# A change to a kernel

A Trainium2 kernel in raw Bass. Each change is traced through the code before it is run; then its result is given, and at the end why.

## The inputs

From the reference program:

~~~python
kernel_name = 'mk_perceiver_d1_seqx_r2_e246e9'
~~~

The reference program's inputs, by name, type and shape:

~~~text
x: float32 [8, 64, 512]
ctx_1024: float32 [8, 1601, 512]
L0_xattn_Wq: float32 [512, 512]
L0_xattn_bq: float32 [512]
L0_xattn_Wk: float32 [512, 512]
L0_xattn_bk: float32 [512]
L0_xattn_Wv: float32 [512, 512]
L0_xattn_bv: float32 [512]
L0_xattn_Wo: float32 [512, 512]
L0_xattn_bo: float32 [512]
L0_attn_Wk: float32 [512, 64]
L0_attn_Wv: float32 [512, 64]
L0_attn_Wq: float32 [8, 512, 64]
L0_attn_Wp: float32 [512, 512]
L0_attn_bp: float32 [512]
L0_ffn_rW: float32 [512, 8]
L0_ffn_rb: float32 [8]
L0_ffn_W1: float32 [8, 512, 2048]
L0_ffn_b1: float32 [8, 2048]
L0_ffn_W2: float32 [8, 2048, 512]
L0_ffn_b2: float32 [8, 512]
L0_ffn_sW1: float32 [2, 512, 2048]
L0_ffn_sb1: float32 [2, 2048]
L0_ffn_sW2: float32 [2, 2048, 512]
L0_ffn_sb2: float32 [2, 512]
~~~

## The kernel

This version passes the check below. Parts that the changes do not touch are left out, as marked.

~~~python
from contextlib import ExitStack
import concourse.bass as bass
from concourse import mybir
F32 = mybir.dt.float32
F32R = mybir.dt.float32r
BF16 = mybir.dt.bfloat16
U32 = mybir.dt.uint32
I32 = mybir.dt.int32
ALU = mybir.AluOpType
ACT = mybir.ActivationFunctionType
AX = mybir.AxisListType
P = 128
D = 512
# ... lines 14 to 18 left out
WID = 322
# ... lines 20 to 29 left out
NBLK = 15
# ... lines 31 to 41 left out
def width(i):
    return PARTS[i % NPT][1]
# ... lines 44 to 100 left out
def build(nc, x, ctx0, ctx1, ctx2, ctx3, ctx4, ctx5, wq, bq, wk, bk, wv, bv, wo, bo, ak, av, aq, ap_, abp, rw, rb,
# ... lines 102 to 104 left out
    with st:
        def sb(name, shape, dt=F32):
            return st.enter_context(nc.sbuf_tensor(name, shape, dt))
        bank = [st.enter_context(nc.psum_tensor(f"bank{i}", [P, 512], F32)) for i in range(4)]
        po = st.enter_context(nc.psum_tensor("po", [P, 2048], F32))
        bank += [po[:, 512 * i:512 * i + 512] for i in range(4)]
        ident = sb("ident", [P, P])
        mask = sb("mask", [P, 64])
        iota8 = sb("iota8", [P, 8])
# ... lines 114 to 123 left out
        bkt = sb("bkt", [P, 4])
        bvt = sb("bvt", [P, 4, 64])
        bot = sb("bot", [P, D])
        bpt = sb("bpt", [P, D])
        rbt = sb("rbt", [P, 8])
        rwt = sb("rwt", [P, 4, 8])
        b1s = sb("b1s", [P, 2, 16])
# ... lines 131 to 137 stand in the diff
        xa = sb("xa", [P, D])
        xaT = sb("xaT", [P, 4, P])
        sm = sb("sm", [P, D])
        K2 = sb("K2", [P, 2, P])
        V2 = sb("V2", [P, P])
# ... lines 143 to 159 left out
        base = sb("base", [P, 8])
# ... lines 161 to 165 left out
        blank = sb("blank", [P, NBLK, 3])
        toki = sb("toki", [P, 4], I32)
        tab = sb("tab", [P, NBLK, 3])
        tabi = sb("tabi", [P, 2, NBLK], U32)
# ... lines 170 to 174 left out
        iotai = xa[:, 0:264].bitcast(I32)
        wT = pT[0:10, :]
        b1r = K2[:, :, :].rearrange("p a k -> p (a k)")[:, 0:16 * NBLK].rearrange("p (k j) -> p k j", j=16)
        part1 = ExitStack()
        def sb1(name, shape, dt=F32):
            return part1.enter_context(nc.sbuf_tensor(name, shape, dt))
        wkh = sb1("wkh", [P, 4, D], F32R)
        wkl = sb1("wkl", [P, 4, D], F32R)
        wvh = sb1("wvh", [P, 4, D], F32R)
        wvl = sb1("wvl", [P, 4, D], F32R)
        cxh = sb1("cxh", [P, 2, 4, WID], F32R)
        cxl = sb1("cxl", [P, 2, 4, WID], F32R)
        ctxt = sb1("ctxt", [P, 4 * WID])
        kh = sb1("kh", [P, 2, 4, WID], F32R)
        kl = sb1("kl", [P, 2, 4, WID], F32R)
# ... lines 190 to 199 left out
        wkt = tt[:, :, :].rearrange("p a (c n) -> p (a c) n", c=2)
# ... lines 201 to 229 left out
        xg = xT[:, 2:4, :].rearrange("p a (t k) -> p a t k", t=4)
        iotaw = xT[:, 0, :].bitcast(I32)
        yr = xT[:, 0:2, :]
        second = (sm, xa, bot, bpt)
        xrows = nc.dram_tensor("xrows", (4 * P, D), F32, kind="Internal").ap()
# ... lines 235 to 246 stand in the diff
        ).split()
        s = {n: st.enter_context(nc.semaphore(n)) for n in names}
        ring_in = [st.enter_context(nc.semaphore(f"ring{i}_in")) for i in range(NR)]
        b1_in = [st.enter_context(nc.semaphore(f"b1_{k}_in")) for k in range(NBLK)]
        pj = [bank[0], bank[1]]
        uses = projections()
        use = {u: n for n, u in enumerate(uses)}
        scb = (bank[2], bank[3])
# ... lines 255 to 258 left out
            return 32 + 8 * k + 4 * kind + q
        def unit_split(m):
            return m if m < 32 else unit_routed(*divmod(m - 32, 4), 1)
        def slot(n):
# ... lines 263 to 268 stand in the diff
        def v_lo(n, kn):
            return bass.AP(tensor=va, offset=2 * D * (n % VR) + 32, ap=[[2 * D * VR, kn], [480, 2], [64, 8], [1, 32]])
        def v_read(n, kn):
            return pj[use["v", n] % 2][0:kn, :].rearrange("p (x e d) -> p e x d", x=8, e=2)
# ... lines 273 to 276 left out
        def gathered_rows(h, l, lo):
            j, e_ = divmod(h, 2)
            r0 = 64 * j + 32 * (1 - e_ if lo else e_)
            a = po[r0:r0 + 32, 1024 * e_:1024 * e_ + 1024].rearrange("p (g c) -> p g c", g=4)
            return a[:, :, 128 * j + 64 * l:128 * j + 64 * l + 64]
        def ctx_views(i):
            n, u = width(i), i % 2
            return (ctxt[:, 0:4 * n].rearrange("p (c k) -> p c k", c=4), cxh[:, u, :, 0:n], cxl[:, u, :, 0:n])
        def sync(e):
# ... lines 286 to 293 stand in the diff
            e.dma_start(wqt[:], wq).then_inc(s["wq_in"], 16)
            for dst, src in ((bqt[:], bq), (bvt[:], bv), (bot[:], bo), (bpt[:], abp), (rbt[:], rb), (rwt[:], rw),
                             (b1s[:, 0, :], b1[8]), (b1s[:, 1, :], b1[9]), (b2t[:], b2), (akt[:], ak), (avt[:], av)):
                e.dma_start(dst, src).then_inc(s["small_in"], 16)
# ... lines 298 to 306 stand in the diff
            load_ctx(2)
            e.wait_ge(s["q_pe"], 4)
            e.dma_start(wot[:], wo).then_inc(s["wo_in"], 16)
            for n in range(NCH):
                for i in range(3, NPART):
                    if first(i - 2) - 2 == n:
# ... lines 313 to 318 stand in the diff
                                ).then_inc(s["yz_in"], 16)
                t = tile(n, 0)
                if t is not None:
                    e.wait_ge(s["wo_pe"], t + 1)
                    e.dma_start(wqt[:], aq).then_inc(s["aq_in"], 16)
                t = tile(n, 3)
                if t is not None:
                    e.wait_ge(s["q2_pe"], t + 1)
                    e.dma_start(wqt[:], ap_).then_inc(s["ap_in"], 16)
                t = tile(n, 11)
                if t is not None:
                    e.wait_ge(s["pr_pe"], t + 1)
                    e.dma_start(wot[:], wo).then_inc(s["wo_in"], 16)
# ... lines 332 to 348 left out
            e.wait_ge(s["k_pe"], 4 * NPART)
# ... lines 350 to 360 left out
            for n in range(8, 32):
                if n == 23:
                    store_rows(3)
                if n == 13:
                    e.wait_ge(s["wo_pe"], 4)
                    e.dma_start(wqt[:], aq).then_inc(s["aq_in"], 16)
                if n == 16:
                    e.wait_ge(s["q2_pe"], 4)
                    e.dma_start(wqt[:], ap_).then_inc(s["ap_in"], 16)
# ... lines 370 to 372 left out
            blocks = e.value_load(kint[0:1, 15:16], min_val=0, max_val=NBLK)
# ... lines 374 to 381 left out
            def load_rest(k):
                if k < NBLK:
# ... lines 384 to 388 left out
            e.wait_ge(s["even_out"], 16 * ((NDIR + 1) // 2))
            e.wait_ge(s["odd_out"], 16 * (NDIR // 2))
            e.dma_start(xn[:], yrows[0:4 * P, :].rearrange("(t p) c -> p t c", p=P)).then_inc(s["y_in"], 16)
            for t in range(4):
                e.dma_start(second[t][:], yrows[4 * P + P * t:5 * P + P * t, :]).then_inc(s["y_in"], 16)
            load_rest(NE)
            for t in range(4):
                e.wait_ge(s["sum_dve"], t + 1)
                e.dma_start(out[t], xres[:, t, :]).then_inc(s["out_in"], 16)
            e.wait_ge(s["out_in"], 64)
        def pool(e):
            e.memset(ident[:], 0.0).then_inc(s["const_pool"], 1)
            e.wait_ge(s["const_pool"], 1)
            e.affine_select(out=ident[:], in_=ident[:], compare_op=ALU.not_equal, fill=1.0, base=0,
                            pattern=[[-1, P]], channel_multiplier=1).then_inc(s["const_pool"], 1)
            e.wait_ge(s["const_pool"], 2)
            e.memset(mask[:], 0.0).then_inc(s["mask_pool"], 1)
            e.wait_ge(s["mask_pool"], 1)
            e.affine_select(out=mask[0:64, :], in_=mask[0:64, :], compare_op=ALU.is_ge, fill=-1e30, base=0,
                            pattern=[[-1, 64]], channel_multiplier=1).then_inc(s["mask_pool"], 1)
            e.wait_ge(s["mask_pool"], 2)
# ... lines 410 to 432 stand in the diff
            e.wait_ge(s["qz_pool"], 2)
            e.memset(sel[:], 0.0).then_inc(s["sel_pool"], 1)
            for h in range(4):
                e.wait_ge(s["sel_pool"], h + 1)
                e.memset(sel[:, h, 32 * h:32 * h + 32], 1.0).then_inc(s["sel_pool"], 1)
            def context_lo(i):
                src, hi, lo = ctx_views(i)
                e.wait_ge(s["ch_act"], i + 1)
                e.tensor_tensor(lo, src, hi.bitcast(F32), ALU.subtract).then_inc(s["cl_pool"], 1)
            def sums(n):
                kn, w, y = chunk(n)[2], n % 2, (n // PER) % 2
                e.wait_ge(s["sl_dve"], 2 * n + 2)
# ... lines 445 to 470 left out
            e.iota(iotaw, pattern=[[1, D]], base=0, channel_multiplier=0).then_inc(s["wide_pool"], 1)
            e.wait_ge(s["rt_dve"], RT_PAY)
            e.wait_ge(s["zero_in"], 16)
            for n_ in range(2):
                for t in range(4):
                    e.indirect_dma_start(table, bass.IndirectOffsetOnAxis(ap=gsi[:, n_, t:t + 1], axis=0),
                                         pay[:, n_, t, :], None).then_inc(s["table_in"], 16)
            e.wait_ge(s["table_in"], 128)
            e.dma_start(tab[:], table.rearrange("(k p) c -> p k c", p=P)).then_inc(s["tab_in"], 16)
            blocks = e.value_load(kint[0:1, 15:16], min_val=0, max_val=NBLK)
            def fetch(k):
                if k == 0:
                    e.wait_ge(s["rt_dve"], RT_TAB)
                    e.wait_ge(s["rows_in"], 64)
                    e.wait_ge(s["pr_pe"], 4)
                elif k >= 2:
                    e.wait_ge(s["tg_pe"], k - 1)
                e.indirect_dma_start(xr[:, k % 2, :], None, xrows,
                                     bass.IndirectOffsetOnAxis(ap=tabi[:, 0, k:k + 1], axis=0)).then_inc(s[("even_in", "odd_in")[k % 2]], 16)
            def fetch_rest(k):
                if k < NBLK:
# ... lines 492 to 494 left out
            def store(k):
                e.wait_ge(s["yh_act"], k + 1)
                if k == 0:
                    e.wait_ge(s["yz_in"], 16)
                e.indirect_dma_start(yrows, bass.IndirectOffsetOnAxis(ap=tabi[:, 1, k:k + 1], axis=0), yr[:, k % 2, :],
                                     None).then_inc(s[("even_out", "odd_out")[k % 2]], 16)
# ... lines 501 to 503 left out
                store(k)
                if k + 3 <= NE:
                    fetch(k + 3)
            fetch_rest(NE + 1)
# ... lines 508 to 530 stand in the diff
                                     start=(c == 0 and x_ == 0), stop=(c == 3 and x_ == 2))
                m.then_inc(s["k_pe"], 1)
            def values(n):
                i, k, kn = chunk(n)
                u = i % 2
                dst = take("v", n)
                if n == 0:
                    e.wait_ge(s["wvl_dve"], 1)
                for c in range(4):
                    for x_, (a, b) in enumerate(three):
                        m = e.matmul(dst[0:kn, :], (cxh, cxl)[a][:, u, c, k * P:k * P + kn], (wvh, wvl)[b][:, c, :],
                                     start=(c == 0 and x_ == 0), stop=(c == 3 and x_ == 2))
                m.then_inc(s["v_pe"], 1)
            def scores(n):
# ... lines 545 to 549 left out
                for hb in range(2):
                    if n:
                        e.wait_ge(s["f_dve"], 2 * (n - 1) + hb + 1)
                    else:
                        e.wait_ge(s["q_act"], 4)
                    if k == 0:
                        e.wait_ge(s["proj_read"], use["k", i, 2 * hb + 1] + 1)
                    for g in (2 * hb, 2 * hb + 1):
                        dst = scb[hb][0:kn, 256 * (g % 2):256 * (g % 2) + 256]
                        for x_, (a, c) in enumerate(three):
                            m = e.matmul(dst, (kh, kl)[a][:, u, g, k * P:k * P + kn], (qbh, qbl)[c][:, b % 2, g, :],
                                         start=(x_ == 0), stop=(x_ == 2))
                    m.then_inc(s["s_pe"], 1)
            def weighted(n):
                kn, w, b = chunk(n)[2], n % 2, n // PER
                head, tail = n % PER == 0, n % PER == PER - 1
                e.wait_ge(s["proj_read"], use["v", n] + 1)
                if head and b:
                    e.wait_ge(s["out_dve"], 8 * b)
                for hb in range(2):
                    e.wait_ge(s["sl_dve"], 2 * n + hb + 1)
                    for p_ in (2 * hb, 2 * hb + 1, 2 * hb + 4, 2 * hb + 5):
                        m = e.matmul(po[:, 256 * p_:256 * p_ + 256], va[0:kn, n % VR, P * p_:P * p_ + P],
                                     sa[0:kn, w, 256 * p_:256 * p_ + 256], start=(head and p_ % 2 == 0),
                                     stop=(tail and p_ % 2 == 1), skip_group_check=True)
                m.then_inc(s["p_pe"], 1)
            def denominators(b):
                dst = take("d", b)
# ... lines 578 to 584 left out
            def output(t):
                dst = take("w", t)
                e.wait_ge(s["cr_dve"], 12 * (2 * t + 1) + 12)
                e.wait_ge(s["wo_in"], 16 * (t + 1))
# ... lines 589 to 591 left out
            def turn(t, dst):
                e.wait_ge(s["xn_dve"], t + 1)
                for c in range(4):
                    m = e.transpose(dst[:, c * P:(c + 1) * P], xn[:, t, c * P:(c + 1) * P], ident[:])
                m.then_inc(s["xt_pe"], 1)
            def gate(t):
                dst = take("g", t)
                e.wait_ge(s["proj_read"], use["t3", t] + 1)
# ... lines 600 to 602 left out
            def turn_third(t):
                dst = take("t3", t)
# ... lines 605 to 608 left out
            def turn_rows(t):
                dst = take("turn", t)
                e.wait_ge(s["xa_dve"], 2 * t + 1)
                for c in range(4):
                    m = e.transpose(dst[:, c * P:(c + 1) * P], xa[:, c * P:(c + 1) * P], ident[:])
                m.then_inc(s["xa_pe"], 1)
            def self_queries(t):
                dst = take("q", t)
                e.wait_ge(s["proj_read"], use["turn", t] + 1)
                e.wait_ge(s["aq_in"], 16 * (t + 1))
                for h in range(4):
                    for c in range(4):
                        m = e.matmul(dst[:, P * h:P * h + P], wqt[:, c, P * h:P * h + P], xaT[:, c, :],
                                     start=(c == 0), stop=(c == 3))
                m.then_inc(s["q2_pe"], 1)
            def self_keys(t):
                dst = take("kv", t)
                if t == 0:
                    e.wait_ge(s["small_in"], 176)
                for c in range(4):
                    e.matmul(dst[:, 0:P], akt[:, c, :], xaT[:, c, :], start=(c == 0), stop=(c == 3))
                for c in range(4):
                    m = e.matmul(dst[:, P:2 * P], xaT[:, c, :], avt[:, c, :], start=(c == 0), stop=(c == 3))
                m.then_inc(s["kv_pe"], 1)
            def self_scores(t):
                dst = take("sc", t)[:].rearrange("p (r m b s) -> p r m b s", r=2, m=2, b=2)
                e.wait_ge(s["proj_read"], use["kv", t] + 1)
                for b in range(2):
                    for mp in range(2):
                        c0 = 256 * b + 128 * mp
                        m = e.matmul(dst[:, :, mp, b, :], Q2[:, c0:c0 + 128], K2[:, :, 64 * b:64 * b + 64],
                                     start=True, stop=True)
                m.then_inc(s["s2_pe"], 1)
            def turn_attention(t):
                dst = take("pt", t)
                e.wait_ge(s["nrm_dve"], 2 * t + 2)
                for hp in range(4):
                    m = e.transpose(dst[:, P * hp:P * hp + P], sm[:, P * hp:P * hp + P], ident[:])
                m.then_inc(s["pt_pe"], 1)
            def attended(t, b):
                dst = take("o", t, b)
                r = slice(64 * b, 64 * b + 64)
                e.wait_ge(s["proj_read"], use["pt", t] + 1)
                e.matmul(dst[:], V2[r, :], pT[r, :], start=True, stop=True).then_inc(s["o_pe"], 1)
            def self_output(t):
                dst = take("pr", t)
                e.wait_ge(s["proj_read"], use["o", t, 1] + 1)
                e.wait_ge(s["ap_in"], 16 * (t + 1))
# ... lines 657 to 670 stand in the diff
            for g in range(4):
                dst = bank[(6, 7, 2, 3)[g]]
# ... lines 673 to 678 stand in the diff
                if s_ % 2 == 0:
                    e.wait_ge(s["wl_dve"], un + 1)
                if s_ >= 2:
                    e.wait_ge(s["ge_act"], s_ - 1)
                else:
                    e.wait_ge(s["f_dve"], 2 * NCH)
                if r == 0:
                    e.wait_ge(s["xl_dve"], 2 * p + 2)
                for i in range(2):
                    dst, k_ = bank[2 + s_ % 2][:, 256 * i:256 * i + 256], 0
                    col = 256 * (s_ % 2) + 128 * i
                    for c in range(4):
                        for w_, x_ in ((wsh, xh), (wsh, xl), (wsl, xh)):
                            m = e.matmul(dst, w_[un % 3][:, 512 * c + col:512 * c + col + 128], x_[p][:, c, :],
# ... lines 693 to 695 left out
            def shared_down(s_):
# ... lines 697 to 703 left out
                for i in range(2):
                    for t in range(2):
                        c0 = 256 * i + P * t
                        for k_, (h_, w_) in enumerate(((hh, wsh), (hh, wsl), (hl, wsh))):
                            m = e.matmul(bank[4 + 2 * p + t][:], h_[:, s_ % 4, c0:c0 + P],
                                         w_[un % 3][:, 512 * (2 * (s_ % 2) + i):512 * (2 * (s_ % 2) + i) + 512],
                                         start=(r == 0 and i == 0 and k_ == 0), stop=True, skip_group_check=True)
                m.then_inc(s["dn_pe"], 1)
            def positions():
                e.wait_ge(s["rt_dve"], RT_SEL8)
                e.wait_ge(s["proj_read"], len(uses))
                for t in range(4):
                    for t_ in range(t + 1):
                        e.matmul(bank[0][:, 8 * t:8 * t + 8], (tri if t_ == t else ones)[:], sel8[:, t_, :],
                                 start=(t_ == 0), stop=(t_ == t))
                for t_ in range(4):
                    m = e.matmul(bank[0][:, 32:40], ones[:], sel8[:, t_, :], start=(t_ == 0), stop=(t_ == 3))
# ... lines 721 to 726 left out
            def output_biases():
                e.wait_ge(s["wT_act"], 1)
                for t in range(4):
                    m = e.matmul(bank[4 + t][:], wT[:, P * t:P * t + P], b2t[:], start=False, stop=True,
                                 skip_group_check=True)
                m.then_inc(s["b2_pe"], 1)
            def turn_fetched(k):
                e.wait_ge(s[("even_in", "odd_in")[k % 2]], 16 * (k // 2) + 16)
# ... lines 735 to 795 left out
            def scattered():
                for t in range(4):
                    for x_, y_ in enumerate((yh, yl)):
                        m = e.matmul(bank[4 + t][:], GT[:, 0, P * t:P * t + P], y_, start=False, stop=True,
                                     skip_group_check=True)
                m.then_inc(s["sc_pe"], 1)
            def routed(k):
                y = k % 2
                for q in range(4):
# ... lines 805 to 816 left out
                    for jj in range(4):
                        for c in range(4):
                            m = e.matmul(bank[q % 2][:, P * jj:P * jj + P],
# ... lines 820 to 822 left out
                if k + 1 < NBLK:
# ... lines 824 to 826 left out
                elif k <= NDIR:
                    e.wait_ge(s["yh_act"], k)
                for q in range(4):
# ... lines 830 to 832 left out
                    for jj in range(4):
                        j = 4 * q + jj
                        for x_, (h_, w_) in enumerate(((hTh, wsh), (hTh, wsl), (hTl, wsh))):
                            m = e.matmul(bank[2][:], h_[:, j, :], w_[r_ % 3][:, 512 * jj:512 * jj + 512],
                                         start=(j == 0 and x_ == 0), stop=(j == 15 and x_ == 2))
                    m.then_inc(s["rd_pe"], 1)
            def rest(k):
                if k < NBLK:
# ... lines 841 to 849 left out
        def act(e):
            def context_hi(i):
                src, hi, lo = ctx_views(i)
                e.wait_ge(s["ctx_in"], 16 * (i + 1))
                if i == 0:
                    e.wait_ge(s["pad_dve"], 4)
                if i >= 2:
                    e.wait_ge(s["k_pe"], 4 * (i - 2) + 4)
                    e.wait_ge(s["v_pe"], first(i - 2) + chunks_of(i - 2))
                e.copy(hi, src).then_inc(s["ch_act"], 1)
            def keys_hi(i, g):
                u, n = i % 2, width(i)
                e.wait_ge(s["k_pe"], 4 * i + g + 1)
                if i == 0 and g == 0:
# ... lines 864 to 870 stand in the diff
                e.wait_ge(s["v_pe"], n + 1)
                if n >= VR:
                    e.wait_ge(s["p_pe"], n - VR + 1)
                e.copy(v_hi(n, kn), v_read(n, kn)).then_inc(s["vh_act"], 1)
            def queries_hi(b, h):
                r = slice(32 * h, 32 * h + 32)
# ... lines 877 to 881 left out
                e.copy(qbh[r, b % 2, :, 64 * h:64 * h + 64], qc[r, :, 64 * b:64 * b + 64]).then_inc(s["qh_act"], 1)
# ... lines 883 to 887 left out
            def turned(t, src):
                e.wait_ge(s["xt_pe"], t + 1)
                e.copy(xT[:, :, t * P:(t + 1) * P],
                       src[:].rearrange("p (c k) -> p c k", c=4)).then_inc(s["xt_act"], 1)
            def split_hi(t):
                e.wait_ge(s["proj_read"], use["t3", t] + 1)
                if t == 2:
                    e.wait_ge(s["d_pe"], NB)
                e.copy(xh[t // 2][:, :, P * (t % 2):P * (t % 2) + P], xaT[:]).then_inc(s["xh_act"], 1)
            def weights_hi(m):
# ... lines 898 to 902 left out
                e.copy(wsh[m % 3][:], ring[slot(un)][:]).then_inc(s["wh_act"], 1)
            def gelu(s_):
# ... lines 905 to 907 left out
                for i in range(2):
                    m = e.activation(hr[:, s_ % 2, 256 * i:256 * i + 256], bank[2 + s_ % 2][:, 256 * i:256 * i + 256],
                                     ACT.Gelu, bias=b1s[:, s_ % NSH // 8, 2 * (s_ % 8) + i:2 * (s_ % 8) + i + 1])
                m.then_inc(s["ge_act"], 1)
            def batch_low(b):
                e.wait_ge(s["p_pe"], PER * b + PER)
                if b:
                    e.wait_ge(s["out_dve"], 8 * b)
                for h in range(4):
# ... lines 917 to 938 stand in the diff
            for g in range(4):
                e.wait_ge(s["q_pe"], g + 1)
                e.activation(qc[:, g, :], bank[(6, 7, 2, 3)[g]][:], ACT.Identity, bias=bqs[:, g:g + 1],
# ... lines 942 to 947 stand in the diff
                    values_hi(n + 1)
                if n < NCH:
                    w, kn = n % 2, chunk(n)[2]
                    if n >= 2:
# ... lines 952 to 956 left out
                    for hb in range(2):
                        r = slice(512 * hb, 512 * hb + 512)
                        e.wait_ge(s["t_act"], 2 * n + hb + 1)
                        e.activation(tt[0:kn, w, r], tt[0:kn, w, r], ACT.Ln, bias=1.0).then_inc(s["ln_act"], 1)
                for i, g in early:
                    keys_hi(i, g)
                if n < NCH:
                    for hb in range(2):
                        r = slice(512 * hb, 512 * hb + 512)
                        e.wait_ge(s["ln_act"], 2 * n + hb + 1)
                        e.activation(tt[0:kn, w, r], tt[0:kn, w, r], ACT.Exp, scale=-1.0).then_inc(s["ex_act"], 1)
                for i, g in late:
                    keys_hi(i, g)
# ... lines 970 to 1004 left out
                if n == ROUTE + 3:
                    e.wait_ge(s["wt_pe"], 1)
                    e.copy(wT, bank[1][0:10, :]).then_inc(s["wT_act"], 1)
            e.wait_ge(s["rt_dve"], RT_INT)
            blocks = e.value_load(kint[0:1, 15:16], min_val=0, max_val=NBLK)
            def routed(k):
                y = k % 2
                for q in range(4):
# ... lines 1013 to 1020 left out
                    for jj in range(4):
                        j = 4 * q + jj
                        m = e.activation(hg[:, q % 2, P * jj:P * jj + P], bank[q % 2][:, P * jj:P * jj + P], ACT.Gelu,
# ... lines 1024 to 1027 left out
                if k == 0:
                    e.wait_ge(s["tab_in"], 16)
                elif 2 <= k <= NDIR + 1:
                    e.wait_ge(s[("even_out", "odd_out")[k % 2]], 16 * (k // 2))
                if k > NDIR:
                    e.wait_ge(s["sc_pe"], k - NDIR)
                e.activation(yr[:, y, :] if k < NDIR else yh, bank[2][:], ACT.Identity, scale=tab[:, k, 1:2]).then_inc(s["yh_act"], 1)
            def rest(k):
                if k < NBLK:
# ... lines 1037 to 1046 left out
            if f < 32:
                e.wait_ge(s["dn_pe" if f % 2 else "hu_pe"], 2 * (f // 2) + 2)
            else:
                e.wait_ge(s["rd_pe"], f - 31)
        def vector(e):
# ... lines 1052 to 1058 stand in the diff
                kn = chunk(n)[2]
                e.wait_ge(s["vh_act"], n + 1)
                e.tensor_tensor(v_lo(n, kn), v_read(n, kn), v_hi(n, kn).bitcast(F32), ALU.subtract).then_inc(s["proj_read"], 1)
            def queries_lo(b, h):
                r = slice(32 * h, 32 * h + 32)
                e.wait_ge(s["qh_act"], 4 * b + h + 1)
                e.tensor_tensor(qbl[r, b % 2, :, 64 * h:64 * h + 64], qc[r, :, 64 * b:64 * b + 64],
                                qbh[r, b % 2, :, 64 * h:64 * h + 64].bitcast(F32),
                                ALU.subtract).then_inc(s["ql_dve"], 1)
            def weights(n, hb):
                kn, w, r = chunk(n)[2], n % 2, slice(512 * hb, 512 * hb + 512)
                e.wait_ge(s["ex_act"], 2 * n + hb + 1)
                e.scalar_tensor_tensor(tt[0:kn, w, r], scb[hb][0:kn, :], 0.0, tt[0:kn, w, r], ALU.max,
                                       ALU.add).then_inc(s["f_dve"], 1)
            def weights_hi(n, hb):
                kn, x_ = chunk(n)[2], slice(4 * hb, 4 * hb + 4)
                e.wait_ge(s["f_dve"], 2 * n + hb + 1)
                if n >= 2:
                    e.wait_ge(s["p_pe"], n - 1)
                e.tensor_copy(s_part(n, kn, 0)[:, :, x_, :], t_read(n, kn)[:, :, x_, :]).then_inc(s["sh_dve"], 1)
            def weights_lo(n, hb):
                kn, x_ = chunk(n)[2], slice(4 * hb, 4 * hb + 4)
                e.wait_ge(s["sh_dve"], 2 * n + hb + 1)
                e.tensor_tensor(s_part(n, kn, 1)[:, :, x_, :], t_read(n, kn)[:, :, x_, :],
                                s_part(n, kn, 0)[:, :, x_, :].bitcast(F32), ALU.subtract).then_inc(s["sl_dve"], 1)
# ... lines 1084 to 1087 left out
            def rows(l, t):
                e.wait_ge(s["rstd_act"], 2 * norm(l, t) + 2)
                if l == 1 and t:
                    e.wait_ge(s["rows_in"], 16 * t)
                e.tensor_scalar(xa[:] if l else xn[:, t, :], xres[:, t, :], mv[:, t, 0:1], rstd[:, t:t + 1],
                                ALU.subtract, ALU.mult).then_inc(s["xa_dve" if l else "xn_dve"], 1)
            def turned(t, src):
                e.wait_ge(s["xt_pe"], t + 1)
                e.tensor_copy(xT[:, :, t * P:(t + 1) * P],
                              src[:].rearrange("p (c k) -> p c k", c=4)).then_inc(s["xt_dve"], 1)
            def rows_turned(t):
                e.wait_ge(s["xa_pe"], t + 1)
                e.tensor_copy(pT, pj[use["turn", t] % 2][:]).then_inc(s["proj_read"], 1)
            def self_queries(t):
                e.wait_ge(s["q2_pe"], t + 1)
                e.tensor_copy(Q2[:].rearrange("p (b h t) -> p b h t", b=2, h=4),
                              pj[use["q", t] % 2][:].rearrange("p (h b t) -> p b h t", b=2, h=4)).then_inc(s["proj_read"], 1)
            def self_keys(t):
                src = pj[use["kv", t] % 2]
                e.wait_ge(s["kv_pe"], t + 1)
                if t == 0:
                    e.wait_ge(s["k2_pool"], 1)
                    e.wait_ge(s["yz_in"], 16)
                for j in range(2):
                    e.tensor_copy(K2[64 * j:64 * j + 64, j, :], src[64 * j:64 * j + 64, 0:P])
                e.tensor_copy(V2[:], src[:, P:2 * P]).then_inc(s["proj_read"], 1)
            def masked(t):
# ... lines 1115 to 1117 left out
                e.scalar_tensor_tensor(smv, pj[use["sc", t] % 2][:].rearrange("p (a s) -> p a s", s=64), ASCALE,
                                       mask[:].unsqueeze(1).to_broadcast([P, 8, 64]), ALU.mult,
                                       ALU.add).then_inc(s["proj_read"], 1)
                e.wait_ge(s["proj_read"], use["sc", t] + 1)
# ... lines 1122 to 1129 left out
            def attention_turned(t):
                e.wait_ge(s["pt_pe"], t + 1)
                e.tensor_copy(pT, pj[use["pt", t] % 2][:]).then_inc(s["proj_read"], 1)
            def attended(t, b):
                ov = oT[:].rearrange("p (h b t) -> p h b t", h=4, b=2)
                e.wait_ge(s["o_pe"], 2 * t + b + 1)
                src = pj[use["o", t, b] % 2][:].rearrange("p (h x t) -> p h x t", h=4, x=2)
# ... lines 1137 to 1139 left out
                m.then_inc(s["proj_read"], 1)
            def self_output(t):
                e.wait_ge(s["pr_pe"], t + 1)
                e.wait_ge(s["bp_pool"], t + 1)
                e.tensor_tensor(xres[:, t, :], pj[use["pr", t] % 2][:], xres[:, t, :],
                                ALU.add).then_inc(s["proj_read"], 1)
            def third_turned(t):
                e.wait_ge(s["t3_pe"], t + 1)
                e.tensor_copy(pT, pj[use["t3", t] % 2][:]).then_inc(s["proj_read"], 1)
            def split_lo(t):
                c = slice(P * (t % 2), P * (t % 2) + P)
                e.wait_ge(s["xh_act"], t + 1)
                e.tensor_tensor(xl[t // 2][:, :, c], xaT[:], xh[t // 2][:, :, c].bitcast(F32),
                                ALU.subtract).then_inc(s["xl_dve"], 1)
            def gated(t):
                e.wait_ge(s["gate_pe"], t + 1)
                e.tensor_tensor(gates[:, t, :], pj[use["g", t] % 2][:, 0:8], rbt[:], ALU.add).then_inc(s["proj_read"], 1)
            def weights_split(m):
                e.wait_ge(s["wh_act"], m + 1)
                e.tensor_tensor(wsl[m % 3][:], ring[slot(unit_split(m))][:], wsh[m % 3][:].bitcast(F32),
                                ALU.subtract).then_inc(s["wl_dve"], 1)
            def hidden(s_):
# ... lines 1162 to 1164 left out
                elif s_ == 0:
# ... lines 1166 to 1168 left out
                e.scalar_tensor_tensor(hl[:, s_ % 4, :], hr[:, s_ % 2, :], 0.5, hh[:, s_ % 4, :].bitcast(F32), ALU.mult,
                                       ALU.subtract).then_inc(s["hd_dve"], 1)
            def batch_out(b, part):
# ... lines 1172 to 1174 left out
                for h in range(4):
                    r = slice(32 * h, 32 * h + 32)
# ... lines 1177 to 1184 left out
            def denominators(b):
# ... lines 1186 to 1188 left out
                e.tensor_copy(rden, pj[use["d", b] % 2][:, 0:256]).then_inc(s["proj_read"], 1)
            def normalised(b, g):
                y = b % 2
                rd = rden[:, 64 * g:64 * g + 64]
                e.wait_ge(s["proj_read"], use["d", b] + 1)
# ... lines 1194 to 1198 left out
                e.tensor_tensor(cU[:, y, g, :], cU[:, y, g, :], rd, ALU.mult).then_inc(s["cr_dve"], 1)
                e.wait_ge(s["cr_dve"], 12 * b + 3 * g + 2)
                e.tensor_tensor(cT[:, g, 64 * y:64 * y + 64], cU[:, y, g, :], bvt[:, g, :],
                                ALU.add).then_inc(s["cr_dve"], 1)
            def output(t):
# ... lines 1204 to 1250 stand in the diff
                count[0] += 1
                e.wait_ge(s["rt_dve"], count[0])
            def experts_chosen():
                e.wait_ge(s["proj_read"], use["g", 3] + 1)
                for t in range(4):
# ... lines 1256 to 1258 left out
                step(e.tensor_tensor(pr[:, :, 0], top[:, :, 1], top[:, :, 0], ALU.subtract))
                step(e.tensor_copy(tif[:], tidx[:]))
                for n_ in range(2):
                    step(e.tensor_tensor(oh[:, n_, :, :], iota8[:].unsqueeze(1).to_broadcast([P, 4, 8]),
# ... lines 1263 to 1274 left out
            def block_starts():
                e.wait_ge(s["pos_pe"], 1)
                step(e.tensor_copy(cnt[:], bank[0][:, 32:40]))
# ... lines 1278 to 1281 left out
                src = nbk[:, 1, :]
                for n_, d in enumerate((1, 2, 4)):
                    step(e.tensor_copy(ends[:, n_, 0:d], src[:, 0:d]))
                    step(e.tensor_tensor(ends[:, n_, d:8], src[:, d:8], src[:, 0:8 - d], ALU.add))
                    src = ends[:, n_, :]
                end = ends[:, 2, :]
                step(e.tensor_tensor(kcmp[:], kio[:], end.unsqueeze(1).to_broadcast([P, 15, 8]), ALU.is_ge))
# ... lines 1289 to 1292 left out
                step(e.tensor_tensor(base[:], end, nbk[:, 1, :], ALU.subtract))
                step(e.scalar_tensor_tensor(gsl[:], base[:].unsqueeze(1).to_broadcast([P, 4, 8]), 128.0,
# ... lines 1295 to 1303 left out
            def listed():
                e.wait_ge(s["tab_in"], 16)
# ... lines 1306 to 1310 left out
            def added(t, src):
                e.tensor_tensor(xres[:, t, :], xres[:, t, :], src, ALU.add).then_inc(s["add_dve"], 1)
# ... lines 1313 to 1316 left out
            def fetched(k):
# ... lines 1318 to 1321 left out
                e.tensor_copy(xg[:, y, :, :],
                              bank[3 if k else 1][:].rearrange("p (c k) -> p c k", c=4)).then_inc(s["xg_dve"], 1)
            for n in range(NSLOT):
# ... lines 1325 to 1328 left out
                if t is not None:
                    if t == 0:
                        e.wait_ge(s["xr_dve"], 4)
                    output(t)
                    e.wait_ge(s["proj_read"], use["w", t] + 1)
# ... lines 1334 to 1353 left out
                if t is not None:
                    self_output(t)
                    e.wait_ge(s["proj_read"], use["pr", t] + 1)
# ... lines 1357 to 1407 left out
            def routed(k):
                for q in range(4):
# ... lines 1410 to 1418 left out
                    e.tensor_tensor(hTl[:, 4 * q:4 * q + 4, :], hv, hTh[:, 4 * q:4 * q + 4, :].bitcast(F32),
                                    ALU.subtract).then_inc(s["rh_dve"], 1)
# ... lines 1421 to 1425 left out
                if k == NDIR:
                    e.wait_ge(s["y_in"], 80)
# ... lines 1428 to 1432 left out
                if k >= NDIR:
                    e.wait_ge(s["yh_act"], k + 1)
                    e.scalar_tensor_tensor(yl, bank[2][:], tab[:, k, 1:2], yh.bitcast(F32), ALU.mult,
                                           ALU.subtract).then_inc(s["yl_dve"], 1)
# ... lines 1437 to 1447 left out
            for t in range(4):
                e.tensor_tensor(xres[:, t, :], bank[4 + t][:], xres[:, t, :], ALU.add).then_inc(s["sum_dve"], 1)
# ... lines 1450 to 1498 left out
~~~

## The check

Each version is built for the chip and then run in the instruction-level simulator with its race detector on. The run must end, and the outputs must be finite and agree with the reference within bounds. A version can fail by a data race, a semaphore race, a deadlock, NaN or inf, wrong values, a read of memory that it has not written, or a refusal by the build. The simulator fills memory that was never written with NaN and refuses most reads of bytes that still belong to an earlier tile.

## Change 1, to the kernel above

~~~diff
--- before.py
+++ after.py
@@ -131,7 +131,6 @@
         kio = sb("kio", [P, 15, 8])
         tri = sb("tri", [P, P], BF16)
         ones = sb("ones", [P, P], BF16)
-        identb = sb("identb", [P, P], BF16)
         b2t = sb("b2t", [10, D])
         akt = sb("akt", [P, 4, 128])
         avt = sb("avt", [P, 4, 128])
@@ -235,12 +234,12 @@
         table = nc.dram_tensor("table", (NBLK * P, 3), F32, kind="Internal").ap()
         yrows = nc.dram_tensor("yrows", (2 * 4 * P + NBLK * P, D), F32, kind="Internal").ap()
         names = (
-            "wk_in wv_in wq_in wo_in aq_in ap_in x_in bk_in small_in ctx_in rows_in zero_in table_in tab_in even_in odd_in even_out odd_out yz_in y_in out_in "
+            "wk_in wk2_in wv_in wq_in wo_in aq_in ap_in x_in bk_in small_in ctx_in rows_in zero_in table_in tab_in even_in odd_in even_out odd_out yz_in y_in out_in "
             "k_pe v_pe s_pe p_pe d_pe wo_pe xt_pe q_pe xa_pe q2_pe kv_pe s2_pe pt_pe o_pe pr_pe t3_pe gate_pe pos_pe wt_pe tg_pe "
             "b2_pe hu_pe dn_pe ru_pe rd_pe sc_pe end_pe "
             "wkh_act wvh_act ch_act kh_act t_act vh_act ln_act ex_act qh_act out_act rstd_act xt_act q_act "
             "exp_act xh_act gap_act wT_act ge_act wh_act rg_act yh_act "
-            "pad_dve eps_dve iota_dve idb_dve wkl_dve wvl_dve cl_dve bqs_dve xr_dve proj_read f_dve sh_dve sl_dve "
+            "pad_dve eps_dve iota_dve ones_dve wkl_dve wvl_dve cl_dve bqs_dve xr_dve proj_read f_dve sh_dve sl_dve "
             "ql_dve out_dve cr_dve bn_dve xn_dve xa_dve xt_dve sm_dve nrm_dve xl_dve rt_dve hd_dve "
             "zero_dve wide_dve wl_dve xg_dve gt_dve rh_dve yl_dve add_dve last_dve sum_dve "
             "const_pool mask_pool iota_pool qz_pool sel_pool cl_pool da_pool k2_pool bp_pool wide_pool"
@@ -263,6 +262,8 @@
             return n % NR
         def ring_value(n):
             return 16 * (n // NR + 1)
+        def key_bank(i, g):
+            return pj[use["k", i, g] % 2] if i else bank[(0, 1, 4, 5)[g]]
         RT_DIFF, RT_SEL8, RT_W, RT_INT, RT_POS, RT_PAY, RT_TAB = 9, 13, 20, 36, 38, 46, 47
         def v_hi(n, kn):
             return bass.AP(tensor=va, offset=2 * D * (n % VR), ap=[[2 * D * VR, kn], [544, 2], [64, 8], [1, 32]])
@@ -286,8 +287,9 @@
             def load_ctx(i):
                 n = width(i)
                 e.dma_start(ctxt[:, 0:4 * n], ctxs[i % NPT][i // NPT]).then_inc(s["ctx_in"], 16)
-            e.dma_start(wkt, wk).then_inc(s["wk_in"], 16)
+            e.dma_start(wkt[:, 0:2, :], wk[:, 0:2, :]).then_inc(s["wk_in"], 16)
             load_ctx(0)
+            e.dma_start(wkt[:, 2:4, :], wk[:, 2:4, :]).then_inc(s["wk2_in"], 16)
             e.dma_start(bkt[:], bk).then_inc(s["bk_in"], 16)
             e.dma_start(xres[:], x).then_inc(s["x_in"], 16)
             e.dma_start(wvt[:], wv).then_inc(s["wv_in"], 16)
@@ -298,9 +300,6 @@
             def store_rows(t):
                 e.wait_ge(s["xa_dve"], 2 * t + 2)
                 e.dma_start(xrows[P * t:P * t + P, :], xa[:]).then_inc(s["rows_in"], 16)
-            e.wait_ge(s["zero_dve"], 2)
-            e.dma_start(table.rearrange("(p k) c -> p (k c)", p=P),
-                        blank[:, :, :].rearrange("p k c -> p (k c)")).then_inc(s["zero_in"], 16)
             e.wait_ge(s["cl_dve"], 1)
             load_ctx(1)
             e.wait_ge(s["cl_pool"], 1)
@@ -313,6 +312,9 @@
                         e.wait_ge(s["cl_pool"], i - 1)
                         load_ctx(i)
                 if n == 3:
+                    e.wait_ge(s["zero_dve"], 2)
+                    e.dma_start(table.rearrange("(p k) c -> p (k c)", p=P),
+                                blank[:, :, :].rearrange("p k c -> p (k c)")).then_inc(s["zero_in"], 16)
                     e.wait_ge(s["k2_pool"], 1)
                     e.dma_start(yrows[0:8 * P, :].rearrange("(p a) (b c) -> p (a b) c", p=P, b=2),
                                 K2[:, :, :].rearrange("p a k -> p (a k)").unsqueeze(1).to_broadcast([P, 16, 256])
@@ -410,23 +412,21 @@
             e.affine_select(out=mask[64:128, :], in_=mask[64:128, :], compare_op=ALU.is_ge, fill=-1e30, base=0,
                             pattern=[[-1, 64]], channel_multiplier=1).then_inc(s["mask_pool"], 1)
             e.wait_ge(s["mask_pool"], 3)
-            e.memset(ones[:], 1.0).then_inc(s["iota_pool"], 1)
+            e.memset(tri[:], 1.0).then_inc(s["iota_pool"], 1)
             e.wait_ge(s["iota_pool"], 1)
-            e.memset(tri[:], 1.0).then_inc(s["iota_pool"], 1)
-            e.wait_ge(s["iota_pool"], 2)
             e.affine_select(out=tri[:], in_=tri[:], compare_op=ALU.is_ge, fill=0.0, base=-1, pattern=[[1, P]],
                             channel_multiplier=-1).then_inc(s["iota_pool"], 1)
+            e.wait_ge(s["iota_pool"], 2)
+            e.iota(iotai[:, 0:P], pattern=[[1, P]], base=0, channel_multiplier=0).then_inc(s["iota_pool"], 1)
             e.wait_ge(s["iota_pool"], 3)
-            e.iota(iotai[:, 0:P], pattern=[[1, P]], base=0, channel_multiplier=0).then_inc(s["iota_pool"], 1)
-            e.wait_ge(s["iota_pool"], 4)
             e.iota(iotai[:, P:P + 120], pattern=[[1, 15], [0, 8]], base=0,
                    channel_multiplier=0).then_inc(s["iota_pool"], 1)
+            e.wait_ge(s["iota_pool"], 4)
+            e.iota(toki[:], pattern=[[P, 4]], base=0, channel_multiplier=1).then_inc(s["iota_pool"], 1)
             e.wait_ge(s["iota_pool"], 5)
-            e.iota(toki[:], pattern=[[P, 4]], base=0, channel_multiplier=1).then_inc(s["iota_pool"], 1)
-            e.wait_ge(s["iota_pool"], 6)
             e.iota(iotai[:, 248:248 + NBLK], pattern=[[1, NBLK]], base=2 * 4 * P,
                    channel_multiplier=NBLK).then_inc(s["iota_pool"], 1)
-            e.wait_ge(s["iota_pool"], 7)
+            e.wait_ge(s["iota_pool"], 6)
             e.memset(qbh[:].bitcast(F32), 0.0).then_inc(s["qz_pool"], 1)
             e.wait_ge(s["qz_pool"], 1)
             e.memset(qbl[:].bitcast(F32), 0.0).then_inc(s["qz_pool"], 1)
@@ -508,23 +508,39 @@
         def pe(e):
             def warm(n, dst):
                 for _ in range(n):
-                    e.matmul(dst[:, 0:P], identb[:], identb[:], start=True, stop=True, skip_group_check=True)
+                    e.matmul(dst[:, 0:P], ones[:], ones[:], start=True, stop=True, skip_group_check=True)
             def take(*what):
                 u = use[what]
                 if u >= 2:
                     e.wait_ge(s["proj_read"], u - 1)
                 return pj[u % 2]
+            def first_keys():
+                n = width(0)
+                for h in range(2):
+                    for x_, (a, b) in enumerate(((0, 0), (1, 0), (0, 1))):
+                        if (h, x_) == (0, 0):
+                            e.wait_ge(s["wkh_act"], 1)
+                            e.wait_ge(s["ch_act"], 1)
+                        elif x_ == 0:
+                            e.wait_ge(s["wkh_act"], 2)
+                        elif x_ == 1:
+                            e.wait_ge(s["wkl_dve"], h + 1)
+                        elif h == 0:
+                            e.wait_ge(s["cl_dve"], 1)
+                        for g in range(4):
+                            for c in (2 * h, 2 * h + 1):
+                                m = e.matmul(key_bank(0, g)[:, 0:n], (wkh, wkl)[a][:, c, g * P:(g + 1) * P],
+                                             (cxh, cxl)[b][:, 0, c, 0:n], start=(x_ == 0 and c == 0),
+                                             stop=(x_ == 2 and c == 3))
+                            if (h, x_) == (1, 2):
+                                m.then_inc(s["k_pe"], 1)
             def keys(i, g):
                 u, n = i % 2, width(i)
                 n += n % 2
                 dst = take("k", i, g)
                 if g == 0:
                     e.wait_ge(s["ch_act"], i + 1)
-                    if i:
-                        e.wait_ge(s["cl_pool"], i)
-                    else:
-                        e.wait_ge(s["wkl_dve"], 2)
-                        e.wait_ge(s["cl_dve"], 1)
+                    e.wait_ge(s["cl_pool"], i)
                 for c in range(4):
                     for x_, (a, b) in enumerate(three):
                         m = e.matmul(dst[:, 0:n], (wkh, wkl)[a][:, c, g * P:(g + 1) * P], (cxh, cxl)[b][:, u, c, 0:n],
@@ -657,14 +673,11 @@
                 for hp in range(4):
                     m = e.matmul(dst[:], oT[:, P * hp:P * hp + P], wqt[:, hp, :], start=(hp == 0), stop=(hp == 3))
                 m.then_inc(s["pr_pe"], 1)
-            e.wait_ge(s["idb_dve"], 1)
-            warm(30, bank[7])
-            for g in range(4):
-                keys(0, g)
-            for n in range(2):
-                values(n)
+            e.wait_ge(s["ones_dve"], 1)
+            warm(44, bank[7])
+            first_keys()
             for t in range(4):
-                turn(t, bank[2 + t])
+                turn(t, bank[(2, 3, 6, 7)[t]])
             e.wait_ge(s["wq_in"], 16)
             e.wait_ge(s["xt_act"], 2)
             e.wait_ge(s["xt_dve"], 2)
@@ -673,6 +686,8 @@
                 for c in range(4):
                     m = e.matmul(dst[:], wqt[:, c, g * P:(g + 1) * P], xT[:, c, :], start=(c == 0), stop=(c == 3))
                 m.then_inc(s["q_pe"], 1)
+            for n in range(2):
+                values(n)
             def shared_up(s_):
                 p, r = divmod(s_, NSH)
                 un = unit_shared(s_, 0)
@@ -864,7 +879,7 @@
                     e.wait_ge(s["bk_in"], 16)
                 if i >= 2 and g == 0:
                     e.wait_ge(s["s_pe"], 2 * (first(i - 2) + chunks_of(i - 2)))
-                e.activation(kh[:, u, g, 0:n], pj[use["k", i, g] % 2][:, 0:n], ACT.Identity,
+                e.activation(kh[:, u, g, 0:n], key_bank(i, g)[:, 0:n], ACT.Identity,
                              bias=bkt[:, g:g + 1]).then_inc(s["kh_act"], 1)
             def values_hi(n):
                 kn = chunk(n)[2]
@@ -917,22 +932,19 @@
                     e.copy(lows[32 * h:32 * h + 32, :, :], gathered_rows(h, 0, True)).then_inc(s["out_act"], 1)
             e.preload_act_table_set("natural_log_exp_and_others")
             e.wait_ge(s["wk_in"], 16)
-            for c in (slice(0, 2), slice(2, 4)):
-                e.copy(wkh[:, c, :], wkt[:, c, :]).then_inc(s["wkh_act"], 1)
+            e.copy(wkh[:, 0:2, :], wkt[:, 0:2, :]).then_inc(s["wkh_act"], 1)
             context_hi(0)
+            e.wait_ge(s["wk2_in"], 16)
+            e.copy(wkh[:, 2:4, :], wkt[:, 2:4, :]).then_inc(s["wkh_act"], 1)
             e.wait_ge(s["eps_dve"], 1)
             for t in range(4):
                 root(0, t)
-            keys_hi(0, 0)
-            keys_hi(0, 1)
+            for g in range(4):
+                keys_hi(0, g)
+            turned(0, bank[2])
+            turned(2, bank[6])
             e.wait_ge(s["wv_in"], 16)
             e.copy(wvh[:], wvt[:]).then_inc(s["wvh_act"], 1)
-            keys_hi(0, 2)
-            keys_hi(0, 3)
-            values_hi(0)
-            values_hi(1)
-            turned(0, bank[2])
-            turned(2, bank[4])
             context_hi(1)
             e.wait_ge(s["bqs_dve"], 1)
             e.wait_ge(s["wvl_dve"], 1)
@@ -942,6 +954,8 @@
                              scale=XSCALE).then_inc(s["q_act"], 1)
             for h in range(4):
                 queries_hi(0, h)
+            values_hi(0)
+            values_hi(1)
             for n in range(NSLOT):
                 early, late = key_groups(n)
                 if 1 <= n < NCH - 1:
@@ -1052,7 +1066,7 @@
             def keys_lo(i, g):
                 u, n = i % 2, width(i)
                 e.wait_ge(s["kh_act"], 4 * i + g + 1)
-                e.scalar_tensor_tensor(kl[:, u, g, 0:n], pj[use["k", i, g] % 2][:, 0:n], bkt[:, g:g + 1],
+                e.scalar_tensor_tensor(kl[:, u, g, 0:n], key_bank(i, g)[:, 0:n], bkt[:, g:g + 1],
                                        kh[:, u, g, 0:n].bitcast(F32), ALU.add,
                                        ALU.subtract).then_inc(s["proj_read"], 1)
             def values_lo(n):
@@ -1204,47 +1218,45 @@
                 e.wait_ge(s["wo_pe"], t + 1)
                 e.tensor_tensor(xres[:, t, :], pj[use["w", t] % 2][:], xres[:, t, :],
                                 ALU.add).then_inc(s["proj_read"], 1)
+            e.memset(ones[:], 1.0).then_inc(s["ones_dve"], 1)
             for t_ in (cxh, cxl):
                 for u in range(2):
                     e.memset(t_[:, u, :, 321:322].bitcast(F32), 0.0).then_inc(s["pad_dve"], 1)
             e.memset(epsb[:], EPS).then_inc(s["eps_dve"], 1)
-            e.wait_ge(s["iota_pool"], 7)
-            e.tensor_copy(iota8[:], iotai[:, 0:8]).then_inc(s["iota_dve"], 1)
-            e.memset(blank[:], 0.0).then_inc(s["zero_dve"], 1)
-            e.wait_ge(s["zero_dve"], 1)
-            e.tensor_copy(blank[:, :, 2], iotai[:, 248:248 + NBLK]).then_inc(s["zero_dve"], 1)
-            e.tensor_copy(kio[:], iotai[:, P:P + 120].rearrange("p (k e) -> p k e", e=8)).then_inc(s["iota_dve"], 1)
-            e.wait_ge(s["const_pool"], 2)
-            e.tensor_copy(identb[:], ident[:]).then_inc(s["idb_dve"], 1)
+            src, hi, lo = ctx_views(0)
             for c in range(2):
                 e.wait_ge(s["wkh_act"], c + 1)
                 e.tensor_tensor(wkl[:, 2 * c:2 * c + 2, :], wkt[:, 2 * c:2 * c + 2, :],
                                 wkh[:, 2 * c:2 * c + 2, :].bitcast(F32), ALU.subtract).then_inc(s["wkl_dve"], 1)
-            src, hi, lo = ctx_views(0)
-            e.wait_ge(s["ch_act"], 1)
-            e.tensor_tensor(lo, src, hi.bitcast(F32), ALU.subtract).then_inc(s["cl_dve"], 1)
+                if c == 0:
+                    e.wait_ge(s["ch_act"], 1)
+                    e.tensor_tensor(lo, src, hi.bitcast(F32), ALU.subtract).then_inc(s["cl_dve"], 1)
             e.wait_ge(s["x_in"], 16)
             for t in range(4):
                 stats_of(0, t)
                 if t:
                     rows(0, t - 1)
             rows(0, 3)
-            keys_lo(0, 0)
-            keys_lo(0, 1)
+            turned(1, bank[3])
+            turned(3, bank[7])
+            for g in range(4):
+                keys_lo(0, g)
             e.wait_ge(s["wvh_act"], 1)
             e.tensor_tensor(wvl[:], wvt[:], wvh[:].bitcast(F32), ALU.subtract).then_inc(s["wvl_dve"], 1)
-            keys_lo(0, 2)
-            keys_lo(0, 3)
-            values_lo(0)
-            values_lo(1)
-            turned(1, bank[3])
-            turned(3, bank[5])
             e.wait_ge(s["small_in"], 176)
             e.tensor_scalar(bqs[:], bqt[:], XSCALE, None, ALU.mult).then_inc(s["bqs_dve"], 1)
             for t in range(4):
                 e.tensor_tensor(xres[:, t, :], xres[:, t, :], bot[:], ALU.add).then_inc(s["xr_dve"], 1)
+            e.wait_ge(s["iota_pool"], 6)
+            e.tensor_copy(iota8[:], iotai[:, 0:8]).then_inc(s["iota_dve"], 1)
+            e.memset(blank[:], 0.0).then_inc(s["zero_dve"], 1)
+            e.wait_ge(s["zero_dve"], 1)
+            e.tensor_copy(blank[:, :, 2], iotai[:, 248:248 + NBLK]).then_inc(s["zero_dve"], 1)
+            e.tensor_copy(kio[:], iotai[:, P:P + 120].rearrange("p (k e) -> p k e", e=8)).then_inc(s["iota_dve"], 1)
             for h in range(4):
                 queries_lo(0, h)
+            values_lo(0)
+            values_lo(1)
             count = [0]
             def step(instruction):
                 instruction.then_inc(s["rt_dve"], 1)
~~~

### Trace

1. The hunks in order.
 - `identb` loses its SBUF tensor.
 - The name list gains `wk2_in`, and `idb_dve` becomes `ones_dve`.
 - `key_bank` is new: banks 0, 1, 4, 5 for part 0, and `pj` otherwise.
 - Sync: `wk` is loaded in two halves, and the zero fill of `table` moves to n == 3.
 - Pool: the `ones` memset goes, so `iota_pool` ends at 6.
 - PE: `warm` uses `ones`; `first_keys` is new; `keys` drops its i == 0 branch; `turn` uses banks 2, 3, 6, 7; `values` moves after the queries.
 - ACT: `keys_hi` reads `key_bank`, `wkh` is copied in two halves under two waits, and `turned` and `values_hi` are reordered.
 - DVE: `ones` is memset here, `keys_lo` reads `key_bank`, the iota copies move later, and the `const_pool` wait goes with `identb`.

2. Split load of `wk`. ACT waits `wk_in` 16 before `wkh[:, 0:2, :]` and `wk2_in` 16 before `wkh[:, 2:4, :]`. DVE reads each half of `wkt` after `wkh_act` c + 1, which follows the matching DMA. Each DMA has its own semaphore, so the full 16 means its data has landed. This is ordered.

3. Does `first_keys` read its operands after they are written? For h = 0, x_ = 0 it waits `wkh_act` 1 and `ch_act` 1. For x_ = 1 it waits `wkl_dve` 1, and for x_ = 2 `cl_dve` 1. For h = 1 it waits `wkh_act` 2 and then `wkl_dve` 2. DVE emits wkl half 0, then the context low, then wkl half 1, and each wait in that chain is fed by ACT without needing PE. No cycle appears.

4. Accumulation in `first_keys`. Four groups are open at once, but each g has its own bank (0, 1, 4, 5), so no `start` clears another group's bits. `start` is at h = 0, x_ = 0, c = 0 and `stop` at h = 1, x_ = 2, c = 3. `k_pe` rises once per g in the last pass, reaching 4, which is what `keys_hi` waits for. The old code rounded n with `n += n % 2`; here `n = width(0)` is used as it stands. Whether that is odd depends on `PARTS`, which is left out, so nothing rests on it.

5. Reuse of the key banks. Assuming keys 0 to 3 hold uses 0 to 3 and the first two values uses 4 and 5 (`projections()` is left out), `take("v", 0)` waits `proj_read` 3 and writes bank 0, and `take("v", 1)` waits 4 and writes bank 1. `keys_lo` 0 and 1 raise `proj_read` to 1 and 2 after the matching `kh_act`, so both readers are finished. Banks 4 and 5 are next written by `weighted(0)`, which waits `use["v", 0] + 1`, after all four key reads. No bank conflict is left there.

6. Turn banks. Bank 7 is used by `warm`, then by `turn(3)`, both on PE. Queries write banks 6, 7, 2, 3 after `xt_act` 2 and `xt_dve` 2. ACT turns banks 2 and 6, DVE banks 3 and 7, two increments each. Ordered.

7. Moved waits for circularity. ACT now runs four roots, `keys_hi` 0 to 3, then `turned`. DVE runs stats and rows, `turned`, then `keys_lo`. PE runs `first_keys`, `turn`, the queries, then `values`. `turn` needs only `xn_dve`, and the queries need `xt_act` and `xt_dve`. `values(0)` needs `wvl_dve`, which follows `keys_lo` and `wvh_act`. `values_hi` comes after `queries_hi`, but PE finishes the queries before `values`, so nothing waits backwards.

8. `ones` and `iota_pool`. DVE memsets `ones` first with `ones_dve` 1, and PE waits for it before `warm`. Pool's increments are now tri memset 1, tri select 2, iota 3, iota 4, toki 5, iota 6, and DVE waits 6. The count agrees. `iotai` lies in `xa`; the DVE line printed as writing `xa` is the one in `rows(l, t)` for nonzero l, later in the stream. The zero fill at n == 3 waits `zero_dve` 2, and pool still waits `zero_in` 16 before its scatter.

9. What went with the removed block? The old DVE code had `e.wait_ge(s["const_pool"], 2)` followed by `e.tensor_copy(identb[:], ident[:])` raising `idb_dve`, and PE began with `e.wait_ge(s["idb_dve"], 1)`. That wait also ordered PE after pool's final write of `ident`, an `affine_select` raising `const_pool` to 2. PE now waits `ones_dve` 1, whose memset is the first instruction of this DVE sequence and waits on nothing.

10. Who still orders `ident` before PE reads it? `turn(t)` issues `e.transpose(dst[:, ...], xn[:, t, ...], ident[:])` after only `e.wait_ge(s["xn_dve"], t + 1)`. For t = 0, `xn_dve` 1 comes from `rows(0, 0)`, which waits `rstd_act` 2 * norm + 2. Before that DVE has passed `wkh_act` 1 and 2, `ch_act` 1 and `x_in` 16. The earlier DVE wait on `iota_pool`, which would also have implied `ident` since pool raises it after waiting `const_pool` 2, now stands after the rows, the `bqs` scaling and the `xr` adds.

11. The other paths into PE before `turn(0)`. `first_keys` waits `wkh_act`, `ch_act`, `wkl_dve`, `cl_dve`. ACT behind those waits `wk_in`, `wk2_in`, `ctx_in`, `pad_dve`; before the roots it waits `eps_dve`. The DMAs concerned are issued by sync with no printed pool wait in front of them. None of these leads to Pool. The bodies of `root` and `stats_of` are left out; their purpose is row statistics, and no printed line gives them a pool dependency.

12. Could timing save it? Pool writes `ident` as its first two instructions, so it is probably finished before the transpose and the values are probably right. The Trainium skill's architecture page says engines are independent processors ordered only through semaphores, and that unsynchronised access to the same memory is a real hazard. A race detector judges order rather than elapsed time, so the write of `ident` on Pool and its read on PE stand unordered.

13. Forecast. The certain fault on the printed lines is the lost ordering between Pool's `affine_select` into `ident` and PE's first `turn`. The accumulation, bank reuse, split load and wait order all close. The odd-width question is open but rests on unseen lines. The expected failure is a data race on SBUF `ident`.

Verdict before the run: it fails with a data race (chance of passing: 7 in 100).

### Result

The version failed with a data race.

~~~text
RaceCondition: Single-core race (core 0)
READ(ident) without proper synchronization with prior op WRITE(ident) which is Pool instruction #7, but this READ is only synchronized with Pool instructions through #4.
Prior Instruction I-17585 :  PL TensorScalarAffineSelect out=[dt.float32@ident_set:[[128, 128], [1, 128]]] in=[R[Pool_val_1065353216_17586], dt.float32@ident_set:[[128, 128], [1, 128]]] base=0 pattern=[[-1, 128]] channel_multiplier=1 compare_op=AluOpType.not_equal fill_value=nan  update:S[const_pool]++1
Current Instruction I-152 :  PE Matmult wait:S[xn_dve]>=1 out=[dt.float32@bank2_set:[[512, 128], [1, 128]]] in=[dt.float32@ident_set:[[128, 128], [1, 128]], dt.float32@xn_set:[[2048, 128], [1, 128]]] start_tensor_calc=True stop_tensor_calc=True is_transpose=True tile_size=(128, 128) tile_position=(0, 0) 
~~~

## Trying a fix

Steps 9 and 10 name this fault: Pool instruction #7 is the `affine_select` into `ident`, I-152 is the transpose of `turn(0)` into bank2 behind `xn_dve` 1, and Pool is covered only through #4. PE needs `const_pool` 2 before its first `turn`.

~~~diff
--- before.py
+++ after.py
@@ -677,4 +677,5 @@
             warm(44, bank[7])
             first_keys()
+            e.wait_ge(s["const_pool"], 2)
             for t in range(4):
                 turn(t, bank[(2, 3, 6, 7)[t]])
~~~

The second increment of `const_pool` belongs to the `affine_select`, so every PE transpose behind the wait follows the finished `ident`. Pool reaches 2 without waiting for PE, so no cycle arises, and the printed lines raise the count no further. `warm` and `first_keys` keep their early start. The remaining risk is a second fault that the first one hid, likely among left-out readers that leaned on the old early Pool waits. Chance of passing: 85 in 100.

The patched version passed the check.

The run confirms that one PE wait on `const_pool` 2 closes the race, and that no fault behind it fails the check; the patched version was not run on a chip. It cures the fault and keeps the whole change, giving up only the freedom of `turn(0)` to start before `ident` is finished. The same wait beside `e.wait_ge(s["ones_dve"], 1)` would also order it, but would hold `warm` and `first_keys` too. The try's worry about left-out readers was a guess, and the check found none.

## Why change 1 failed

A read on one engine is ordered after a write on another only through a chain of semaphores; the Trainium skill's architecture page says so. Before the change, `idb_dve` carried that chain although no line of `turn` named it: the copy into `identb` itself followed `const_pool` 2. `xn_dve` carried a second chain, because DVE passed its waits on `iota_pool` 7 and `const_pool` 2 before `rows(0, 0)`. The change removed the `const_pool` wait and moved the `iota_pool` wait behind the rows, so both chains went. The chip likewise has no order here, so a late select would give PE a half-built identity and wrong transposes. Pool's early start makes that improbable, but nothing guarantees it (not run).

The trace in hindsight. The forecast was right. Steps 9 to 11 decided it, and they hold: the removed `const_pool` wait, the `xn_dve` wait alone in `turn`, and no other printed path from Pool to PE.

Step 11 rested on the left-out bodies of `root` and `stats_of`; the message settles that they bring no sufficient Pool edge. Step 5 assumed the order in `projections()`, and step 4 left the odd width open. The patched version passes with both unchanged, so neither hides a fault that the check finds.

To carry over. When a wait, or a copy such as `identb` that stood behind one, is removed or moved later, list the accesses that it ordered, on its own engine and on the engines that wait for that engine. Find for each a remaining chain of waits that reaches the other access, here the last write of `ident`.
